# A change to a kernel

A Trainium2 kernel in raw Bass. Each change is traced through the code before it is run; then its result is given, and at the end why.

## The inputs

From the reference program:

~~~python
kernel_name = 'mk_adj_ffn_d1_adj_r2_86e5a4'
~~~

The reference program's inputs, by name, type and shape:

~~~text
x: float32 [512, 128]
adj: int32 [512, 512]
L0_gnn_h_neigh: float32 [512, 128]
L0_gnn_Wq: float32 [128, 128]
L0_gnn_bq: float32 [128]
L0_gnn_Wk: float32 [128, 128]
L0_gnn_bk: float32 [128]
L0_gnn_Wv: float32 [128, 128]
L0_gnn_bv: float32 [128]
L0_gnn_Wo: float32 [128, 128]
L0_gnn_bo: float32 [128]
L0_gnn_E: float32 [2, 128]
L0_ffn_Wr: float32 [128, 8]
L0_ffn_br: float32 [8]
L0_ffn_ln_g: float32 [8, 128]
L0_ffn_ln_b: float32 [8, 128]
L0_ffn_W1: float32 [8, 128, 512]
L0_ffn_b1: float32 [8, 512]
L0_ffn_W2: float32 [8, 512, 128]
L0_ffn_b2: float32 [8, 128]
~~~

## The kernel

This version passes the check below. Parts that the changes do not touch are left out, as marked.

~~~python
from contextlib import ExitStack
import concourse.bass as bass
from concourse import mybir
ALU = mybir.AluOpType
ACT = mybir.ActivationFunctionType
F32 = mybir.dt.float32
F32R = mybir.dt.float32r
BF16 = mybir.dt.bfloat16
I32 = mybir.dt.int32
U32 = mybir.dt.uint32
P = 128
EPS = 1e-5
MASKED = -1e9
LOWEST_MAX = -1e8
TINY = 1e-30
HEAD_ROWS = 32
PARTS = 2
def gnn_ffn_kernel(nc, x, adj, h_neigh, Wq, bq, Wk, bk, Wv, bv, Wo, bo, E, Wr, br, ln_g, ln_b, W1, b1, W2, b2, out):
    T, D = x.shape
    N = h_neigh.shape[0]
    NE, _, F = W1.shape
    NT, NI, FC = T // P, N // P, F // P
    DH = 16
    H = D // DH
    G = 4
    NG = H // G
    HT = 2
    NHALF = NT // HT
    TOK = HT * P
    NU = NHALF * NG
    KROWS = 96
    MAXROW = 4 * DH
    assert D == P and N == 512 and T == 512 and H == 8
    NS_U = HT * G
    NIP = NI // 2
    NX_U = NIP * G
    LEAD = NS_U + 6
    NP_RING = 2 * G
    NXE_RING = 3
    NH_RING = 8
    HALF_E = NE * FC
    C_E1, C_BK, C_BQ, NEARLY = 0, 1, 2, 3
    C_B1, C_G, C_B = NEARLY, NEARLY + NE * FC, NEARLY + NE * FC + NE
    NROWS = NE * FC + 2 * NE
    with ExitStack() as ctx:
        def sb(name, shape, dt):
            return ctx.enter_context(nc.sbuf_tensor(name, shape, dt))
        def sem(name):
            return ctx.enter_context(nc.semaphore(name))
        bank = [ctx.enter_context(nc.psum_tensor(f"bank{i}", [P, 512], F32)) for i in range(8)]
        S_BANK, X_BANK, O_BANK, MISC = [0, 1], [2, 3, 4], [5, 6], 7
        x_sb = sb("x_sb", [P, NT, D], F32)
        adj_sb = sb("adj_sb", [P, NT, N], I32)
        hn_sb = sb("hn_sb", [P, NI, D], F32)
        w_sb = sb("w_sb", [P, 3, D], F32)
        wo_sb = sb("wo_sb", [P, D], F32)
        rows_early = sb("rows_early", [NEARLY, D], F32)
        rows = sb("rows", [NROWS, D], F32)
        bv_bc = sb("bv_bc", [P, D], F32)
        bo_bc = sb("bo_bc", [P, D], F32)
# ... lines 61 to 65 left out
        ident = sb("ident", [P, P], F32)
        identb = sb("identb", [P, P], BF16)
        pick_q = sb("pick_q", [P, PARTS, H, MAXROW], F32R)
        pick_k = sb("pick_k", [P, PARTS, H, MAXROW], F32R)
        half_pow = sb("half_pow", [P, NT], F32)
        euler = sb("euler", [P, HT], F32)
        expert_no = sb("expert_no", [P, NE], F32)
        stats = sb("stats", [P, NT, 6], F32)
# ... lines 74 to 79 left out
        wT = sb("wT", [P, 4, D], F32)
        cols = sb("cols", [P, NEARLY + NROWS], F32)
        msgT = sb("msgT", [P, N], F32)
        q_full = sb("q_full", [P, T], F32)
        q_part = sb("q_part", [P, PARTS, T], F32R)
        k_part = sb("k_part", [P, PARTS, N], F32R)
        QA = sb("QA", [KROWS, H, T], F32R)
        KA = sb("KA", [KROWS, H, N], F32R)
        Va = sb("Va", [P, NI, H, HEAD_ROWS], F32)
        maskb = sb("maskb", [P, NT, N], BF16)
# ... lines 90 to 95 left out
        PT = sb("PT", [P, NP_RING, 512], F32)
# ... lines 97 to 124 left out
        k_full = xe[:, 0:N // TOK, :].rearrange("p a n -> p (a n)")
        xe_part = sb("xe_part", [P, NXE_RING, PARTS, TOK], F32R)
        hid = PT[:, :, 0:TOK]
        acc = sb("acc", [P, 2, NT, D], F32)
        in_hn, in_w, in_wo, in_rows, in_bc, in_adj = (sem(n) for n in ("in_hn", "in_w", "in_wo", "in_rows", "in_bc", "in_adj"))
        in_x = [sem(f"in_x_{half}") for half in range(NHALF)]
        in_early, cols_early_ready, early_done = sem("in_early"), sem("cols_early_ready"), sem("early_done")
        in_adj2, in_bc2 = sem("in_adj2"), sem("in_bc2")
        in_small, in_w1, in_w2 = sem("in_small"), [sem(f"in_w1_{e}") for e in range(NE)], [sem(f"in_w2_{e}") for e in range(NE)]
        ident_ready, pick_zero, pick_ready, const_ready, pool_step = sem("ident_ready"), sem("pick_zero"), sem("pick_ready"), sem("const_ready"), sem("pool_step")
        dve_step, act_step = sem("dve_step"), sem("act_step")
        var1_ready, rstd1_ready, xn1_ready, xn1T_ready = sem("var1_ready"), sem("rstd1_ready"), sem("xn1_ready"), sem("xn1T_ready")
        xT_done, w_done, hT_done, rows_done, wo_done, q_done, k_done, v_done, mT_done = (
            sem(n) for n in ("xT_done", "w_done", "hT_done", "rows_done", "wo_done", "q_done", "k_done", "v_done", "mT_done"))
        wT_ready, cols_ready, msgT_ready, kfull_ready, qpart_ready, kpart_ready = (
            sem(n) for n in ("wT_ready", "cols_ready", "msgT_ready", "kfull_ready", "qpart_ready", "kpart_ready"))
        va_ready, maskb_ready, maskT_ready, woT_ready, xb_ready = (
            sem(n) for n in ("va_ready", "maskb_ready", "maskT_ready", "woT_ready", "xb_ready"))
        maskb2_ready = sem("maskb2_ready")
# ... lines 144 to 155 left out
            sem(n) for n in ("w1hi_ready", "w1part_ready", "xe_ready", "f1_done", "hid_ready", "f2_done", "y_used", "stored"))
        block = ctx.enter_context(nc.Block())
        unit = [(half, g) for half in range(NHALF) for g in range(NG)]
        picks = [(what, pair) for g in range(NG) for what in (0, 1) for pair in (2 * g, 2 * g + 1)]
        picks += [(2, pair) for pair in range(H // 2)]
        PICK_BANK = [4, 6, 3]
        def tile_of(r):
            return r // 2 % HT, 2 * (r // (2 * HT)) + r % 2
        @block.sync
        def _(sp):
            sp.dma_start(x_sb[:, 0:HT, :], x[0:TOK, :].rearrange("(t p) d -> p t d", p=P)).then_inc(in_x[0], 16)
            sp.dma_start(rows_early[C_E1:C_E1 + 1, :], E[1:2, :]).then_inc(in_early, 16)
            sp.dma_start(w_sb[:, 1, :], Wk).then_inc(in_w, 16)
            sp.dma_start(w_sb[:, 0, :], Wq).then_inc(in_w, 16)
            sp.dma_start(adj_sb[:, 0:HT, :], adj[0:TOK, :].rearrange("(t p) n -> p t n", p=P)).then_inc(in_adj, 16)
            sp.dma_start(x_sb[:, HT:NT, :], x[TOK:T, :].rearrange("(t p) d -> p t d", p=P)).then_inc(in_x[1], 16)
            sp.dma_start(adj_sb[:, HT:NT, :], adj[TOK:T, :].rearrange("(t p) n -> p t n", p=P)).then_inc(in_adj2, 16)
            sp.dma_start(wo_sb[:], Wo).then_inc(in_wo, 16)
            for e in range(NE):
                sp.dma_start(w1_sb[:, e, :], W1[e]).then_inc(in_w1[e], 16)
            for u, (half, g) in enumerate(unit):
                sp.wait_ge(nmaxT_ready, u + 1)
                sp.dma_start(QA[MAXROW:MAXROW + PARTS, G * g:G * g + G, half * TOK:(half + 1) * TOK].bitcast(F32),
                             nmaxT[:, u, :]).then_inc(nmax_in, 16)
                if u < NE // 2:
                    for e in (2 * u, 2 * u + 1):
                        sp.dma_start(w2_sb[:, e, :, :], W2[e].rearrange("(c p) d -> p c d", p=P)).then_inc(in_w2[e], 16)
            for half in range(NHALF):
                sp.wait_ge(y_used, NE * (half + 1))
                sp.dma_start(out[half * TOK:(half + 1) * TOK, :].rearrange("(t p) d -> p t d", p=P),
                             acc[:, (NE - 1) % 2, half * HT:(half + 1) * HT, :]).then_inc(stored, 16)
            sp.wait_ge(stored, 16 * NHALF)
        @block.gpsimd
        def _(pool):
            steps = [0]
            def step(ins):
                steps[0] += 1
                ins.then_inc(pool_step, 1)
                pool.wait_ge(pool_step, steps[0])
            step(pool.memset(ident[:], 0.0))
            pool.affine_select(out=ident[:], in_=ident[:], compare_op=ALU.not_equal, fill=1.0, base=0,
                               pattern=[[-1, P]], channel_multiplier=1).then_inc(ident_ready, 1)
            pool.memset(half_pow[:], -0.5)
            pool.memset(euler[:], 2.718281828459045)
            step(pool.memset(identb[:], 0.0))
            pool.affine_select(out=identb[:], in_=identb[:], compare_op=ALU.not_equal, fill=1.0, base=0,
                               pattern=[[-1, P]], channel_multiplier=1).then_inc(ident_ready, 1)
            for half in range(NHALF):
                pool.wait_ge(var1_ready, half + 1)
                pool.tensor_tensor(rstd[:, half * HT:(half + 1) * HT], var_eps[:, half * HT:(half + 1) * HT],
                                   half_pow[:, 0:HT], ALU.pow).then_inc(rstd1_ready, 1)
                pool.wait_ge(rstd1_ready, half + 1)
                pool.memset((KA, QA)[half][MAXROW:KROWS, :, :].bitcast(F32), (1.0, 0.0)[half]).then_inc(const_ready, 1)
                pool.wait_ge(const_ready, half + 1)
            pool.dma_start(bv_bc[:], bv.partition_broadcast(P)).then_inc(in_bc, 16)
            pool.memset(Va[:], 0.0).then_inc(const_ready, 1)
            pool.wait_ge(const_ready, 3)
            pool.memset(Va[:, :, :, DH:DH + 1], 1.0).then_inc(const_ready, 1)
            pool.wait_ge(const_ready, 4)
            pool.dma_start(rows[0:NE * FC, :], b1.rearrange("e (c p) -> (e c) p", p=P)).then_inc(in_rows, 16)
            pool.dma_start(rows[NE * FC:NE * FC + NE, :], ln_g).then_inc(in_rows, 16)
            pool.dma_start(rows[NE * FC + NE:NROWS, :], ln_b).then_inc(in_rows, 16)
            pool.dma_start(bo_bc[:], bo.partition_broadcast(P)).then_inc(in_bc2, 16)
            pool.dma_start(br_bc[:], br.partition_broadcast(P)).then_inc(in_bc2, 16)
            pool.dma_start(wr_sb[:], Wr).then_inc(in_small, 16)
            pool.dma_start(b2_sb[:], b2).then_inc(in_small, 16)
            pool.wait_ge(in_adj2, 16)
            for t in range(HT, NT):
                pool.tensor_scalar(maskb[:, t, :], adj_sb[:, t, :], 0.0, MASKED, ALU.is_equal, ALU.mult).then_inc(maskb2_ready, 1)
            pool.iota(expert_no[:], pattern=[[1, NE]], base=0, channel_multiplier=0,
                      allow_small_or_imprecise_dtypes=True).then_inc(const_ready, 1)
            pool.wait_ge(in_bc2, 32)
            for t in range(NT):
                last = pool.tensor_tensor(xb[:, t, :], x_sb[:, t, :], bo_bc[:], ALU.add)
            last.then_inc(xb_ready, 1)
            def w1_rest(e):
                pool.wait_ge(w1hi_ready, e + 1)
                pool.tensor_tensor(w1_part[:, e, 1, :], w1_sb[:, e, :], w1_part[:, e, 0, :].bitcast(F32),
                                   ALU.subtract).then_inc(w1part_ready, 1)
            for e in range(NE // 2):
                w1_rest(e)
            for half in range(NHALF):
                ts = slice(half * HT, (half + 1) * HT)
                pool.wait_ge(vw_ready, half + 1)
                pool.tensor_tensor(rvw[:, ts, :].rearrange("p t k -> p (t k)"), vw[:, ts, :].rearrange("p t k -> p (t k)"),
                                   half_pow[:], ALU.pow).then_inc(rvw_ready, 1)
                pool.wait_ge(gap_ready, half + 1)
                pool.tensor_tensor(egap[:, ts], euler[:], gap[:, ts], ALU.pow).then_inc(egap_ready, 1)
                if half == 0:
                    for e in range(NE // 2, NE):
                        w1_rest(e)
        @block.tensor
        def _(pe):
            misc_uses = [(cols_early_ready, 1)]
            pe.wait_ge(ident_ready, 1)
            pe.wait_ge(in_hn, 16)
            for i in range(NI):
                last = pe.transpose(bank[2][:, i * P:(i + 1) * P], hn_sb[:, i, :], ident[:])
            last.then_inc(hT_done, 1)
            pe.wait_ge(in_early, 16 * NEARLY)
            pe.transpose(bank[MISC][:, 0:NEARLY], rows_early[:], ident[0:NEARLY, 0:NEARLY]).then_inc(early_done, 1)
            pe.wait_ge(in_w, 48)
            for k in range(3):
                last = pe.transpose(bank[1][:, k * P:(k + 1) * P], w_sb[:, k, :], ident[:])
            last.then_inc(w_done, 1)
            def transpose_xn1(half):
                pe.wait_ge(xn1_ready, half + 1)
                if half == 1:
                    pe.wait_ge(msgT_ready, 1)
                for k in range(HT):
                    last = pe.transpose(bank[(0, 2)[half]][:, k * P:(k + 1) * P], xn1[:, half * HT + k, :], ident[:])
                last.then_inc(xT_done, 1)
            def project_q(half):
                pe.wait_ge(xn1T_ready, half + 1)
                b = bank[(3, 2)[half]][:, half * TOK:(half + 1) * TOK]
                pe.matmul(b, wT[:, 0, :], xn1T[:, half * TOK:(half + 1) * TOK], start=True, stop=True).then_inc(q_done, 1)
            def project_v():
                for i in range(NI):
                    last = pe.matmul(bank[5][:, i * P:(i + 1) * P], msgT[:, i * P:(i + 1) * P], wT[:, 2, :], start=True, stop=True)
                last.then_inc(v_done, 1)
            transpose_xn1(0)
            pe.wait_ge(wT_ready, 1)
            pe.wait_ge(msgT_ready, 1)
            pe.matmul(bank[4][:], wT[:, 1, :], msgT[:], start=True, stop=True).then_inc(k_done, 1)
            project_q(0)
            def pick(n):
                what, pair = picks[n]
                half = max(what - 1, 0)
                at = slice(0, N) if what == 0 else slice(half * TOK, (half + 1) * TOK)
                src, pick_w = (k_part, pick_k) if what == 0 else (q_part, pick_q)
                if what == 0:
                    pe.wait_ge(kpart_ready, 1)
                else:
                    pe.wait_ge(qpart_ready, half + 1)
                pe.wait_ge(pick_ready, 2 * PARTS)
                if n >= len(PICK_BANK):
                    pe.wait_ge(heads_ready, 2 * (n - len(PICK_BANK) + 1))
                b = bank[PICK_BANK[n % len(PICK_BANK)]]
                for part in range(PARTS):
                    last = pe.matmul(b[:, at], pick_w[:, part, 2 * pair:2 * pair + 2, :].rearrange("p a r -> p (a r)"),
                                     src[:, part, at], start=(part == 0), stop=(part == PARTS - 1))
                last.then_inc(picked, 1)
            def score(n):
                u, r = n // NS_U, n % NS_U
                half, g = unit[u]
                t, j = tile_of(r)
                t += half * HT
                if t % HT == 0:
                    pe.wait_ge(heads_ready, 2 * picks.index((1 + half, (G * g + j) // 2)) + 1 + j % 2)
                if n >= 2:
                    pe.wait_ge(s_used, n - 1)
                pe.matmul(bank[S_BANK[n % 2]][:], QA[:, G * g + j, t * P:(t + 1) * P], KA[:, G * g + j, :],
                          start=True, stop=True).then_inc(s_done, 1)
            def transpose_maxima(u):
                pe.wait_ge(nmax_ready, u + 1)
                misc_free()
                for t in range(HT):
                    last = pe.transpose(bank[MISC][0:PARTS * G, t * P:(t + 1) * P],
                                        nmax_part[:, u, t, :, :].bitcast(F32).rearrange("p a b -> p (a b)"), ident[:])
                last.then_inc(nmaxT_done, 1)
                misc_uses.append((nmaxT_ready, u + 1))
            def misc_free():
                if misc_uses:
                    pe.wait_ge(*misc_uses[-1])
# ... lines 320 to 353 left out
            def transpose_output(u):
                pe.wait_ge(o_ready, u + 1)
                misc_free()
                for t in range(HT):
                    last = pe.transpose(bank[MISC][:, t * P:(t + 1) * P], O_sb[:, u, t * P:(t + 1) * P], ident[:])
                last.then_inc(oT_done, 1)
                misc_uses.append((onat_ready, u + 1))
            def transpose_normalised(half):
                misc_free()
                for t in range(HT):
                    last = pe.transpose(bank[MISC][:, t * P:(t + 1) * P],
                                        o_nat[:, half, t, :, :].rearrange("p h d -> p (h d)"), ident[:])
                last.then_inc(onatT_done, 1)
                misc_uses.append((onatT_ready, half + 1))
            def project(half):
                misc_free()
                for t in range(HT):
                    last = pe.matmul(bank[MISC][:, t * P:(t + 1) * P], o_natT[:, half, t * P:(t + 1) * P], wT[:, 3, :],
                                     start=True, stop=True)
                last.then_inc(proj_done, 1)
                misc_uses.append((x2_ready, half + 1))
            def transpose_xn2(half):
                pe.wait_ge(xn2_ready, half + 1)
                misc_free()
                for t in range(HT):
                    last = pe.transpose(bank[MISC][:, t * P:(t + 1) * P], xn2[:, half * HT + t, :], ident[:])
                last.then_inc(xn2T_done, 1)
                misc_uses.append((xn2T_ready, half + 1))
            def route(half):
                pe.wait_ge(in_small, 32)
                misc_free()
                for t in range(HT):
                    last = pe.matmul(bank[MISC][:, t * NE:(t + 1) * NE], xn2T[:, half, t * P:(t + 1) * P], wr_sb[:],
                                     start=True, stop=True)
                last.then_inc(logits_done, 1)
                misc_uses.append((logits_used, half + 1))
            def transpose_weights(half):
                pe.wait_ge(wexp_ready, half + 1)
                misc_free()
                for t in range(HT):
                    last = pe.transpose(bank[MISC][0:NE, t * P:(t + 1) * P], wexp[:, half * HT + t, :], ident[:])
                last.then_inc(wexpT_done, 1)
                misc_uses.append((wexpT_ready, half + 1))
            def output_bias(half):
                misc_free()
                for t in range(HT):
                    last = pe.matmul(bank[MISC][:, t * P:(t + 1) * P], wexpT[:, half, t * P:(t + 1) * P], b2_sb[:],
                                     start=True, stop=True)
                last.then_inc(b2_done, 1)
                misc_uses.append((acc0_ready, half + 1))
# ... lines 404 to 431 left out
            def transpose_masks(half):
                pe.wait_ge(ident_ready, 2)
                if half == 0:
                    pe.wait_ge(maskb_ready, HT)
                else:
                    pe.wait_ge(maskb2_ready, HT)
                misc_free()
                b = bank[MISC][:].bitcast(BF16)
                for i in range(NI):
                    for k in range(HT):
                        last = pe.transpose(b[:, i * TOK + k * P:i * TOK + (k + 1) * P],
                                            maskb[:, half * HT + k, i * P:(i + 1) * P], identb[:])
                last.then_inc(mT_done, 1)
                misc_uses.append((maskT_ready, half + 1))
            pick(0)
            pick(1)
            pick(2)
            pe.wait_ge(const_ready, 2)
            for n in range(G):
                score(n)
            pick(3)
            project_v()
            for n in range(G, NS_U):
                score(n)
                pick(n)
            transpose_xn1(1)
            transpose_masks(0)
            project_q(1)
            pe.wait_ge(in_rows, 16 * 3)
            pe.wait_ge(in_wo, 16)
            misc_free()
            pe.transpose(bank[MISC][:, 0:NROWS], rows[:], ident[0:NROWS, 0:NROWS])
            pe.transpose(bank[MISC][:, P:2 * P], wo_sb[:], ident[:]).then_inc(rows_done, 1)
            misc_uses.append((woT_ready, 1))
            for n in range(NS_U, NS_U + 2):
# ... lines 467 to 497 left out
        def _(act):
            steps = [0]
            act.dma_start(hn_sb[:], h_neigh.rearrange("(i p) d -> p i d", p=P)).then_inc(in_hn, 16)
            act.dma_start(rows_early[C_BK:C_BK + 1, :], bk.rearrange("(a d) -> a d", a=1)).then_inc(in_early, 16)
            act.dma_start(rows_early[C_BQ:C_BQ + 1, :], bq.rearrange("(a d) -> a d", a=1)).then_inc(in_early, 16)
            act.dma_start(w_sb[:, 2, :], Wv).then_inc(in_w, 16)
            act.wait_ge(early_done, 1)
            act.activation(cols[:, 0:NEARLY], bank[MISC][:, 0:NEARLY], ACT.Copy).then_inc(cols_early_ready, 1)
            act.wait_ge(cols_early_ready, 1)
            act.wait_ge(hT_done, 1)
            act.activation(msgT[:], bank[2][:], ACT.Identity, bias=cols[:, C_E1:C_E1 + 1]).then_inc(msgT_ready, 1)
            act.wait_ge(w_done, 1)
            act.activation(wT[:, 0:3, :].rearrange("p a d -> p (a d)"), bank[1][:, 0:3 * P], ACT.Copy).then_inc(wT_ready, 1)
            act.wait_ge(k_done, 1)
            act.activation(k_full[:], bank[4][:], ACT.Identity, bias=cols[:, C_BK:C_BK + 1]).then_inc(kfull_ready, 1)
            def heads(n):
                what, pair = picks[n]
                at = slice(0, N) if what == 0 else slice((what - 1) * TOK, what * TOK)
                act.wait_ge(picked, n + 1)
                for a in range(2):
                    act.activation((QA if what else KA)[0:MAXROW, 2 * pair + a, at],
                                   bank[PICK_BANK[n % len(PICK_BANK)]][64 * a:64 * (a + 1), at], ACT.Copy).then_inc(heads_ready, 1)
            for n in range(H):
                heads(n)
            act.wait_ge(xT_done, 2)
            act.activation(xn1T[:, TOK:T], bank[2][:, 0:TOK], ACT.Copy).then_inc(xn1T_ready, 1)
            def masks(half):
                act.wait_ge(mT_done, half + 1)
                act.activation(maskT[:, :, half * TOK:(half + 1) * TOK], bank[MISC][:].bitcast(BF16).rearrange("p (i t) -> p i t", i=NI),
                               ACT.Copy).then_inc(maskT_ready, 1)
# ... lines 528 to 532 left out
            def maxima(u):
                act.wait_ge(nmaxT_done, u + 1)
                act.activation(nmaxT[:, u, :], bank[MISC][0:PARTS * G, 0:TOK], ACT.Copy).then_inc(nmaxT_ready, 1)
            def exponential(n):
                act.wait_ge(st_done, n + 1)
                if n >= NP_RING:
                    act.wait_ge(pv_done, n // G - 1)
                act.activation(PT[:, n % NP_RING, :], bank[X_BANK[n % len(X_BANK)]][:], ACT.Exp).then_inc(exp_done, 1)
            def output(u):
                act.wait_ge(pv_done, NIP * (u + 1))
                act.activation(O_sb[:, u, :], bank[O_BANK[u % 2]][:, 0:TOK], ACT.Copy).then_inc(o_ready, 1)
            def w1_rounded(e):
                act.wait_ge(in_w1[e], 16)
                act.activation(w1_part[:, e, 0, :], w1_sb[:, e, :], ACT.Copy).then_inc(w1hi_ready, 1)
            def from_misc(done, dst, ready, half, rows_=P):
                act.wait_ge(done, half + 1)
                act.activation(dst, bank[MISC][0:rows_, 0:TOK], ACT.Copy).then_inc(ready, 1)
# ... lines 550 to 583 left out
        def _(dve):
            steps = [0]
            def step(ins):
                steps[0] += 1
                ins.then_inc(dve_step, 1)
                dve.wait_ge(dve_step, steps[0])
            def first_norm(half):
                ts = range(half * HT, (half + 1) * HT)
                dve.wait_ge(in_x[half], 16)
                for t in ts:
                    last = dve.bn_stats(stats[:, t, :], x_sb[:, t, :])
                step(last)
                for t in ts:
                    last = dve.bn_aggr(mv[:, t, :], stats[:, t, :])
                step(last)
                dve.tensor_scalar(var_eps[:, half * HT:(half + 1) * HT], mv[:, half * HT:(half + 1) * HT, 1], EPS, None,
                                  ALU.add).then_inc(var1_ready, 1)
            def first_norm_b(half):
                dve.wait_ge(rstd1_ready, half + 1)
                for t in range(half * HT, (half + 1) * HT):
                    last = dve.tensor_scalar(xn1[:, t, :], x_sb[:, t, :], mv[:, t, 0:1], rstd[:, t:t + 1], ALU.subtract, ALU.mult)
                last.then_inc(xn1_ready, 1)
            def queries(half):
                at = slice(half * TOK, (half + 1) * TOK)
                dve.wait_ge(q_done, half + 1)
                step(dve.tensor_scalar(q_full[:, at], bank[(3, 2)[half]][:, at], cols[:, C_BQ:C_BQ + 1], float(DH) ** -0.5,
                                       ALU.add, ALU.mult))
                step(dve.tensor_copy(q_part[:, 0, at], q_full[:, at]))
                dve.tensor_tensor(q_part[:, 1, at], q_full[:, at], q_part[:, 0, at].bitcast(F32), ALU.subtract).then_inc(qpart_ready, 1)
            dve.memset(pick_q[:].bitcast(F32), 0.0).then_inc(pick_zero, 1)
            dve.memset(pick_k[:].bitcast(F32), 0.0).then_inc(pick_zero, 1)
            first_norm(0)
            dve.wait_ge(pick_zero, 2)
            dve.wait_ge(ident_ready, 1)
            head_rows = ident[:].rearrange("p (h d) -> p h d", d=DH).unsqueeze(2).broadcast_to([P, H, 2, DH])
            for part in range(PARTS):
                q_cols = pick_q[:, part, :, :].rearrange("p h (c r d) -> p h c r d", c=2, d=DH)[:, :, part, :, :]
                k_cols = pick_k[:, part, :, :].rearrange("p h (r c d) -> p h r c d", c=2, d=DH)[:, :, :, part, :]
                dve.tensor_copy(q_cols, head_rows).then_inc(pick_ready, 1)
                dve.tensor_copy(k_cols, head_rows).then_inc(pick_ready, 1)
            first_norm_b(0)
            dve.wait_ge(xT_done, 1)
            dve.tensor_copy(xn1T[:, 0:TOK], bank[0][:, 0:TOK]).then_inc(xn1T_ready, 1)
            first_norm(1)
            dve.wait_ge(kfull_ready, 1)
            step(dve.tensor_copy(k_part[:, 0, :], k_full[:]))
            dve.tensor_tensor(k_part[:, 1, :], k_full[:], k_part[:, 0, :].bitcast(F32), ALU.subtract).then_inc(kpart_ready, 1)
            dve.wait_ge(cols_early_ready, 1)
            queries(0)
            dve.wait_ge(in_adj, 16)
            for t in range(HT):
                dve.tensor_scalar(maskb[:, t, :], adj_sb[:, t, :], 0.0, MASKED, ALU.is_equal, ALU.mult).then_inc(maskb_ready, 1)
            first_norm_b(1)
            def values():
                dve.wait_ge(v_done, 1)
                dve.wait_ge(in_bc, 16)
                dve.wait_ge(const_ready, 4)
                for i in range(NI):
                    last = dve.tensor_tensor(Va[:, i, :, 0:DH], bank[5][:, i * P:(i + 1) * P].rearrange("p (h d) -> p h d", d=DH),
                                             bv_bc[:].rearrange("p (h d) -> p h d", d=DH), ALU.add)
                last.then_inc(va_ready, 1)
            def maximum(n):
                u, r = n // NS_U, n % NS_U
                t, j = tile_of(r)
                if n == 0:
                    dve.wait_ge(maskb_ready, HT)
                if n == NG * NS_U:
                    dve.wait_ge(maskb2_ready, HT)
                dve.wait_ge(s_done, n + 1)
                dve.tensor_tensor_reduce(out=junk[:, n % 2, :], in0=bank[S_BANK[n % 2]][:],
                                         in1=maskb[:, unit[u][0] * HT + t, :], scale=1.0, scalar=-3e38,
                                         op0=ALU.add, op1=ALU.max, accum_out=mx[:, u, t * G + j:t * G + j + 1]).then_inc(s_used, 1)
            def negative_maxima(u):
                dve.wait_ge(s_used, NS_U * (u + 1))
                nm = nmax[:, u, :].rearrange("p (t j) -> p t j", j=G)
                step(dve.tensor_scalar(nmax[:, u, :], mx[:, u, :], LOWEST_MAX, -1.0, ALU.max, ALU.mult))
                step(dve.tensor_copy(nmax_part[:, u, :, 0, :], nm))
                dve.tensor_tensor(nmax_part[:, u, :, 1, :], nm, nmax_part[:, u, :, 0, :].bitcast(F32),
                                  ALU.subtract).then_inc(nmax_ready, 1)
            def normalise(u):
                half, g = unit[u]
                dve.wait_ge(oT_done, u + 1)
                o = bank[MISC][:, 0:TOK].rearrange("p (t j r) -> p t j r", t=HT, j=G)
                d = den[:, u, :].rearrange("p (t j) -> p t j", j=G)
                step(dve.tensor_scalar(d, o[:, :, :, DH], TINY, None, ALU.max))
                step(dve.reciprocal(rden[:, u, :], den[:, u, :]))
                for t in range(HT):
                    r = rden[:, u, t * G:(t + 1) * G].unsqueeze(2).broadcast_to([P, G, DH])
                    last = dve.tensor_tensor(o_nat[:, half, t, G * g:G * g + G, :], o[:, t, :, 0:DH], r, ALU.mult)
                last.then_inc(onat_ready, 1)
# ... lines 674 to 688 left out
            def second_norms_b(half):
                ts = slice(half * HT, (half + 1) * HT)
                dve.wait_ge(rvw_ready, half + 1)
                for t in range(half * HT, (half + 1) * HT):
                    last = dve.tensor_scalar(xn2[:, t, :], x2[:, t, :], mv2[:, t, 0:1], rvw[:, t, 1:2], ALU.subtract, ALU.mult)
                last.then_inc(xn2_ready, 1)
                step(dve.tensor_tensor(sw[:, ts], vw[:, ts, 1], rvw[:, ts, 1], ALU.mult))
                step(dve.tensor_tensor(sdb[:, ts], sw[:, ts], rvw[:, ts, 0], ALU.mult))
# ... lines 697 to 714 left out
            def router_b(half):
                ts, tiles = slice(half * HT, (half + 1) * HT), range(half * HT, (half + 1) * HT)
                dve.wait_ge(egap_ready, half + 1)
                step(dve.tensor_scalar(dgap[:, ts], egap[:, ts], 1.0, None, ALU.add))
                step(dve.reciprocal(wtop[:, ts, 0], dgap[:, ts]))
                step(dve.tensor_tensor(wtop[:, ts, 1], wtop[:, ts, 0], egap[:, ts], ALU.mult))
                dve.wait_ge(const_ready, 5)
                for t in tiles:
                    dve.tensor_scalar(wfirst[:, t, :], expert_no[:], top_no[:, t, 0:1], wtop[:, t, 0:1], ALU.is_equal, ALU.mult)
                    last = dve.tensor_scalar(wsecond[:, t, :], expert_no[:], top_no[:, t, 1:2], wtop[:, t, 1:2], ALU.is_equal, ALU.mult)
                step(last)
                dve.tensor_tensor(wexp[:, ts, :], wfirst[:, ts, :], wsecond[:, ts, :], ALU.add).then_inc(wexp_ready, 1)
            def start_sum(half):
                ts = slice(half * HT, (half + 1) * HT)
                dve.wait_ge(b2_done, half + 1)
                dve.tensor_tensor(acc[:, 1, ts, :], bank[MISC][:, 0:TOK].rearrange("p (t d) -> p t d", d=D), x2[:, ts, :],
                                  ALU.add).then_inc(acc0_ready, 1)
                dve.wait_ge(acc0_ready, half + 1)
            def expert_in(m):
                half, e = m // NE, m % NE
                if e == 0:
                    dve.wait_ge(cols_ready, 1)
                    dve.wait_ge(xn2T_ready, half + 1)
                if m >= NXE_RING:
                    dve.wait_ge(f1_done, FC * (m - NXE_RING + 1))
                z = m % NXE_RING
                step(dve.tensor_scalar(xe[:, z, :], xn2T[:, half, :], cols[:, C_G + e:C_G + e + 1], cols[:, C_B + e:C_B + e + 1],
                                       ALU.mult, ALU.add))
                step(dve.tensor_copy(xe_part[:, z, 0, :], xe[:, z, :]))
                dve.tensor_tensor(xe_part[:, z, 1, :], xe[:, z, :], xe_part[:, z, 0, :].bitcast(F32), ALU.subtract).then_inc(xe_ready, 1)
            def add_expert(m):
                half, e = m // NE, m % NE
                if e == 0:
                    dve.wait_ge(wexp_ready, half + 1)
                dve.wait_ge(f2_done, FC * (m + 1))
                for k in range(HT):
                    t = half * HT + k
                    last = dve.scalar_tensor_tensor(out=acc[:, e % 2, t, :], in0=bank[S_BANK[m % 2]][:, k * P:(k + 1) * P],
                                                    scalar=wexp[:, t, e:e + 1], in1=acc[:, 1 - e % 2, t, :],
                                                    op0=ALU.mult, op1=ALU.add)
                last.then_inc(y_used, 1)
                dve.wait_ge(y_used, m + 1)
# ... lines 757 to 791 left out
_INS = ['x', 'adj', 'L0_gnn_h_neigh', 'L0_gnn_Wq', 'L0_gnn_bq', 'L0_gnn_Wk', 'L0_gnn_bk', 'L0_gnn_Wv', 'L0_gnn_bv',
        'L0_gnn_Wo', 'L0_gnn_bo', 'L0_gnn_E', 'L0_ffn_Wr', 'L0_ffn_br', 'L0_ffn_ln_g', 'L0_ffn_ln_b', 'L0_ffn_W1',
        'L0_ffn_b1', 'L0_ffn_W2', 'L0_ffn_b2']
_OUTS = [((512, 128), 'float32')]
def kernel(**inputs):
# ... lines 797 to 802 left out
    for name in _INS:
        a = _np.ascontiguousarray(inputs[name])
        arrays[f"in_{name}_dram"] = a
        args.append(nc.dram_tensor(f"in_{name}_dram", a.shape, _mybir.dt.from_np(a.dtype), kind="ExternalInput").ap())
    for i, (shape, dtype) in enumerate(_OUTS):
        dt = _mybir.dt.from_np(_np.dtype(dtype))
        args.append(nc.dram_tensor(f"out_{i}_dram", shape, dt, kind="ExternalOutput").ap())
# ... lines 810 to 814 left out
~~~

## The check

Each version is built for the chip and then run in the instruction-level simulator with its race detector on. The run must end, and the outputs must be finite and agree with the reference within bounds. A version can fail by a data race, a semaphore race, a deadlock, NaN or inf, wrong values, a read of memory that it has not written, or a refusal by the build. The simulator fills memory that was never written with NaN and refuses most reads of bytes that still belong to an earlier tile.

## Change 1, to the kernel above

~~~diff
--- before.py
+++ after.py
@@ -30,6 +30,7 @@
     NU = NHALF * NG
     KROWS = 96
     MAXROW = 4 * DH
+    WARM0, WARM1, WARM2 = 6, 0, 0
     assert D == P and N == 512 and T == 512 and H == 8
     NS_U = HT * G
     NIP = NI // 2
@@ -54,7 +55,8 @@
         hn_sb = sb("hn_sb", [P, NI, D], F32)
         w_sb = sb("w_sb", [P, 3, D], F32)
         wo_sb = sb("wo_sb", [P, D], F32)
-        rows_early = sb("rows_early", [NEARLY, D], F32)
+        row_e1 = sb("row_e1", [1, D], F32)
+        rows_qk = sb("rows_qk", [2, D], F32)
         rows = sb("rows", [NROWS, D], F32)
         bv_bc = sb("bv_bc", [P, D], F32)
         bo_bc = sb("bo_bc", [P, D], F32)
@@ -67,6 +69,8 @@
         identb = sb("identb", [P, P], BF16)
         pick_q = sb("pick_q", [P, PARTS, H, MAXROW], F32R)
         pick_k = sb("pick_k", [P, PARTS, H, MAXROW], F32R)
+        warm = sb("warm", [P, 512], BF16)
+        scrap = sb("scrap", [P, 1], F32)
         half_pow = sb("half_pow", [P, NT], F32)
         euler = sb("euler", [P, HT], F32)
         expert_no = sb("expert_no", [P, NE], F32)
@@ -80,7 +84,7 @@
         wT = sb("wT", [P, 4, D], F32)
         cols = sb("cols", [P, NEARLY + NROWS], F32)
         msgT = sb("msgT", [P, N], F32)
-        q_full = sb("q_full", [P, T], F32)
+        q_full = sb("q_full", [P, TOK], F32)
         q_part = sb("q_part", [P, PARTS, T], F32R)
         k_part = sb("k_part", [P, PARTS, N], F32R)
         QA = sb("QA", [KROWS, H, T], F32R)
@@ -126,9 +130,14 @@
         xe_part = sb("xe_part", [P, NXE_RING, PARTS, TOK], F32R)
         hid = PT[:, :, 0:TOK]
         acc = sb("acc", [P, 2, NT, D], F32)
-        in_hn, in_w, in_wo, in_rows, in_bc, in_adj = (sem(n) for n in ("in_hn", "in_w", "in_wo", "in_rows", "in_bc", "in_adj"))
+        in_hn, in_wo, in_rows, in_bc, in_adj = (sem(n) for n in ("in_hn", "in_wo", "in_rows", "in_bc", "in_adj"))
         in_x = [sem(f"in_x_{half}") for half in range(NHALF)]
-        in_early, cols_early_ready, early_done = sem("in_early"), sem("cols_early_ready"), sem("early_done")
+        in_e1, in_bias_rows, in_wk, in_wq, in_wv = (sem(n) for n in ("in_e1", "in_bias_rows", "in_wk", "in_wq", "in_wv"))
+        e1_ready, cols_early_ready, early_done = sem("e1_ready"), sem("cols_early_ready"), sem("early_done")
+        wq_done, wk_done, wv_done, wqT_ready, wkT_ready, wvT_ready, khi_ready = (
+            sem(n) for n in ("wq_done", "wk_done", "wv_done", "wqT_ready", "wkT_ready", "wvT_ready", "khi_ready"))
+        va_const_ready, expert_no_ready, warm_ready, half_pow_ready = (
+            sem(n) for n in ("va_const_ready", "expert_no_ready", "warm_ready", "half_pow_ready"))
         in_adj2, in_bc2 = sem("in_adj2"), sem("in_bc2")
         in_small, in_w1, in_w2 = sem("in_small"), [sem(f"in_w1_{e}") for e in range(NE)], [sem(f"in_w2_{e}") for e in range(NE)]
         ident_ready, pick_zero, pick_ready, const_ready, pool_step = sem("ident_ready"), sem("pick_zero"), sem("pick_ready"), sem("const_ready"), sem("pool_step")
@@ -156,7 +165,7 @@
             sem(n) for n in ("w1hi_ready", "w1part_ready", "xe_ready", "f1_done", "hid_ready", "f2_done", "y_used", "stored"))
         block = ctx.enter_context(nc.Block())
         unit = [(half, g) for half in range(NHALF) for g in range(NG)]
-        picks = [(what, pair) for g in range(NG) for what in (0, 1) for pair in (2 * g, 2 * g + 1)]
+        picks = [(what, pair) for pair in range(H // 2) for what in (0, 1)]
         picks += [(2, pair) for pair in range(H // 2)]
         PICK_BANK = [4, 6, 3]
         def tile_of(r):
@@ -164,13 +173,17 @@
         @block.sync
         def _(sp):
             sp.dma_start(x_sb[:, 0:HT, :], x[0:TOK, :].rearrange("(t p) d -> p t d", p=P)).then_inc(in_x[0], 16)
-            sp.dma_start(rows_early[C_E1:C_E1 + 1, :], E[1:2, :]).then_inc(in_early, 16)
-            sp.dma_start(w_sb[:, 1, :], Wk).then_inc(in_w, 16)
-            sp.dma_start(w_sb[:, 0, :], Wq).then_inc(in_w, 16)
+            sp.dma_start(w_sb[:, 1, :], Wk).then_inc(in_wk, 16)
+            sp.dma_start(rows_qk[0:1, :], bk.rearrange("(a d) -> a d", a=1)).then_inc(in_bias_rows, 16)
+            sp.dma_start(rows_qk[1:2, :], bq.rearrange("(a d) -> a d", a=1)).then_inc(in_bias_rows, 16)
             sp.dma_start(adj_sb[:, 0:HT, :], adj[0:TOK, :].rearrange("(t p) n -> p t n", p=P)).then_inc(in_adj, 16)
-            sp.dma_start(x_sb[:, HT:NT, :], x[TOK:T, :].rearrange("(t p) d -> p t d", p=P)).then_inc(in_x[1], 16)
+            sp.dma_start(w_sb[:, 2, :], Wv).then_inc(in_wv, 16)
             sp.dma_start(adj_sb[:, HT:NT, :], adj[TOK:T, :].rearrange("(t p) n -> p t n", p=P)).then_inc(in_adj2, 16)
+            sp.dma_start(bv_bc[:], bv.partition_broadcast(P)).then_inc(in_bc, 16)
             sp.dma_start(wo_sb[:], Wo).then_inc(in_wo, 16)
+            sp.dma_start(rows[0:NE * FC, :], b1.rearrange("e (c p) -> (e c) p", p=P)).then_inc(in_rows, 16)
+            sp.dma_start(rows[NE * FC:NE * FC + NE, :], ln_g).then_inc(in_rows, 16)
+            sp.dma_start(rows[NE * FC + NE:NROWS, :], ln_b).then_inc(in_rows, 16)
             for e in range(NE):
                 sp.dma_start(w1_sb[:, e, :], W1[e]).then_inc(in_w1[e], 16)
             for u, (half, g) in enumerate(unit):
@@ -192,38 +205,46 @@
                 steps[0] += 1
                 ins.then_inc(pool_step, 1)
                 pool.wait_ge(pool_step, steps[0])
+            pool.dma_start(row_e1[:], E[1:2, :]).then_inc(in_e1, 16)
             step(pool.memset(ident[:], 0.0))
             pool.affine_select(out=ident[:], in_=ident[:], compare_op=ALU.not_equal, fill=1.0, base=0,
                                pattern=[[-1, P]], channel_multiplier=1).then_inc(ident_ready, 1)
             pool.memset(half_pow[:], -0.5)
-            pool.memset(euler[:], 2.718281828459045)
-            step(pool.memset(identb[:], 0.0))
-            pool.affine_select(out=identb[:], in_=identb[:], compare_op=ALU.not_equal, fill=1.0, base=0,
-                               pattern=[[-1, P]], channel_multiplier=1).then_inc(ident_ready, 1)
-            for half in range(NHALF):
+            step(pool.memset(euler[:], 2.718281828459045))
+            def rest_rows(dst, value):
+                rest[0] += 1
+                pool.memset(dst.bitcast(F32), value).then_inc(const_ready, 1)
+            def first_rstd(half):
+                pool.wait_ge(const_ready, rest[0])
                 pool.wait_ge(var1_ready, half + 1)
                 pool.tensor_tensor(rstd[:, half * HT:(half + 1) * HT], var_eps[:, half * HT:(half + 1) * HT],
                                    half_pow[:, 0:HT], ALU.pow).then_inc(rstd1_ready, 1)
                 pool.wait_ge(rstd1_ready, half + 1)
-                pool.memset((KA, QA)[half][MAXROW:KROWS, :, :].bitcast(F32), (1.0, 0.0)[half]).then_inc(const_ready, 1)
-                pool.wait_ge(const_ready, half + 1)
-            pool.dma_start(bv_bc[:], bv.partition_broadcast(P)).then_inc(in_bc, 16)
-            pool.memset(Va[:], 0.0).then_inc(const_ready, 1)
-            pool.wait_ge(const_ready, 3)
-            pool.memset(Va[:, :, :, DH:DH + 1], 1.0).then_inc(const_ready, 1)
-            pool.wait_ge(const_ready, 4)
-            pool.dma_start(rows[0:NE * FC, :], b1.rearrange("e (c p) -> (e c) p", p=P)).then_inc(in_rows, 16)
-            pool.dma_start(rows[NE * FC:NE * FC + NE, :], ln_g).then_inc(in_rows, 16)
-            pool.dma_start(rows[NE * FC + NE:NROWS, :], ln_b).then_inc(in_rows, 16)
+            rest = [0]
+            rest_rows(QA[MAXROW:KROWS, 0:G, 0:TOK], 0.0)
+            first_rstd(0)
+            rest_rows(KA[MAXROW:KROWS, 0:G, :], 1.0)
+            first_rstd(1)
+            rest_rows(QA[MAXROW:KROWS, G:H, 0:TOK], 0.0)
+            rest_rows(KA[MAXROW:KROWS, G:H, :], 1.0)
+            pool.wait_ge(const_ready, rest[0])
+            step(pool.memset(identb[:], 0.0))
+            pool.affine_select(out=identb[:], in_=identb[:], compare_op=ALU.not_equal, fill=1.0, base=0,
+                               pattern=[[-1, P]], channel_multiplier=1).then_inc(ident_ready, 1)
+            step(pool.memset(Va[:], 0.0))
+            pool.memset(Va[:, :, :, DH:DH + 1], 1.0).then_inc(va_const_ready, 1)
+            pool.wait_ge(va_const_ready, 1)
+            rest_rows(QA[MAXROW:KROWS, :, TOK:T], 0.0)
+            pool.wait_ge(const_ready, rest[0])
+            pool.wait_ge(in_adj2, 16)
+            for t in range(HT, NT):
+                pool.tensor_scalar(maskb[:, t, :], adj_sb[:, t, :], 0.0, MASKED, ALU.is_equal, ALU.mult).then_inc(maskb2_ready, 1)
+            pool.iota(expert_no[:], pattern=[[1, NE]], base=0, channel_multiplier=0,
+                      allow_small_or_imprecise_dtypes=True).then_inc(expert_no_ready, 1)
             pool.dma_start(bo_bc[:], bo.partition_broadcast(P)).then_inc(in_bc2, 16)
             pool.dma_start(br_bc[:], br.partition_broadcast(P)).then_inc(in_bc2, 16)
             pool.dma_start(wr_sb[:], Wr).then_inc(in_small, 16)
             pool.dma_start(b2_sb[:], b2).then_inc(in_small, 16)
-            pool.wait_ge(in_adj2, 16)
-            for t in range(HT, NT):
-                pool.tensor_scalar(maskb[:, t, :], adj_sb[:, t, :], 0.0, MASKED, ALU.is_equal, ALU.mult).then_inc(maskb2_ready, 1)
-            pool.iota(expert_no[:], pattern=[[1, NE]], base=0, channel_multiplier=0,
-                      allow_small_or_imprecise_dtypes=True).then_inc(const_ready, 1)
             pool.wait_ge(in_bc2, 32)
             for t in range(NT):
                 last = pool.tensor_tensor(xb[:, t, :], x_sb[:, t, :], bo_bc[:], ALU.add)
@@ -247,17 +268,22 @@
         @block.tensor
         def _(pe):
             misc_uses = [(cols_early_ready, 1)]
+            def keep_warm(times):
+                for _ in range(times):
+                    pe.matmul(bank[5][:], warm[:, 0:P], warm[:], start=True, stop=True)
+            pe.wait_ge(warm_ready, 1)
+            keep_warm(WARM0)
             pe.wait_ge(ident_ready, 1)
             pe.wait_ge(in_hn, 16)
             for i in range(NI):
                 last = pe.transpose(bank[2][:, i * P:(i + 1) * P], hn_sb[:, i, :], ident[:])
             last.then_inc(hT_done, 1)
-            pe.wait_ge(in_early, 16 * NEARLY)
-            pe.transpose(bank[MISC][:, 0:NEARLY], rows_early[:], ident[0:NEARLY, 0:NEARLY]).then_inc(early_done, 1)
-            pe.wait_ge(in_w, 48)
-            for k in range(3):
-                last = pe.transpose(bank[1][:, k * P:(k + 1) * P], w_sb[:, k, :], ident[:])
-            last.then_inc(w_done, 1)
+            pe.wait_ge(in_e1, 16)
+            pe.transpose(bank[MISC][:, C_E1:C_E1 + 1], row_e1[:], ident[0:1, 0:1]).then_inc(early_done, 1)
+            pe.wait_ge(in_wk, 16)
+            pe.transpose(bank[1][:, P:2 * P], w_sb[:, 1, :], ident[:]).then_inc(wk_done, 1)
+            pe.wait_ge(in_wq, 16)
+            pe.transpose(bank[6][:, 0:P], w_sb[:, 0, :], ident[:]).then_inc(wq_done, 1)
             def transpose_xn1(half):
                 pe.wait_ge(xn1_ready, half + 1)
                 if half == 1:
@@ -267,17 +293,28 @@
                 last.then_inc(xT_done, 1)
             def project_q(half):
                 pe.wait_ge(xn1T_ready, half + 1)
+                pe.wait_ge(wqT_ready, 1)
                 b = bank[(3, 2)[half]][:, half * TOK:(half + 1) * TOK]
                 pe.matmul(b, wT[:, 0, :], xn1T[:, half * TOK:(half + 1) * TOK], start=True, stop=True).then_inc(q_done, 1)
+            def transpose_wv():
+                pe.wait_ge(in_wv, 16)
+                pe.wait_ge(wqT_ready, 1)
+                pe.transpose(bank[6][:, 0:P], w_sb[:, 2, :], ident[:]).then_inc(wv_done, 1)
             def project_v():
+                pe.wait_ge(wvT_ready, 1)
                 for i in range(NI):
                     last = pe.matmul(bank[5][:, i * P:(i + 1) * P], msgT[:, i * P:(i + 1) * P], wT[:, 2, :], start=True, stop=True)
                 last.then_inc(v_done, 1)
             transpose_xn1(0)
-            pe.wait_ge(wT_ready, 1)
+            pe.wait_ge(in_bias_rows, 32)
+            pe.wait_ge(e1_ready, 1)
+            pe.transpose(bank[MISC][:, C_BK:C_BQ + 1], rows_qk[:], ident[0:2, 0:2]).then_inc(early_done, 1)
+            pe.wait_ge(wkT_ready, 1)
             pe.wait_ge(msgT_ready, 1)
             pe.matmul(bank[4][:], wT[:, 1, :], msgT[:], start=True, stop=True).then_inc(k_done, 1)
             project_q(0)
+            transpose_wv()
+            keep_warm(WARM1)
             def pick(n):
                 what, pair = picks[n]
                 half = max(what - 1, 0)
@@ -288,6 +325,8 @@
                 else:
                     pe.wait_ge(qpart_ready, half + 1)
                 pe.wait_ge(pick_ready, 2 * PARTS)
+                if n == 1:
+                    pe.wait_ge(wvT_ready, 1)
                 if n >= len(PICK_BANK):
                     pe.wait_ge(heads_ready, 2 * (n - len(PICK_BANK) + 1))
                 b = bank[PICK_BANK[n % len(PICK_BANK)]]
@@ -300,6 +339,10 @@
                 half, g = unit[u]
                 t, j = tile_of(r)
                 t += half * HT
+                if n == NS_U:
+                    pe.wait_ge(const_ready, 4)
+                if n == NG * NS_U:
+                    pe.wait_ge(const_ready, 5)
                 if t % HT == 0:
                     pe.wait_ge(heads_ready, 2 * picks.index((1 + half, (G * g + j) // 2)) + 1 + j % 2)
                 if n >= 2:
@@ -445,15 +488,13 @@
                 misc_uses.append((maskT_ready, half + 1))
             pick(0)
             pick(1)
-            pick(2)
+            keep_warm(WARM2)
             pe.wait_ge(const_ready, 2)
-            for n in range(G):
+            for n in range(NS_U):
                 score(n)
-            pick(3)
+                if n < H - 2:
+                    pick(n + 2)
             project_v()
-            for n in range(G, NS_U):
-                score(n)
-                pick(n)
             transpose_xn1(1)
             transpose_masks(0)
             project_q(1)
@@ -498,18 +539,25 @@
         def _(act):
             steps = [0]
             act.dma_start(hn_sb[:], h_neigh.rearrange("(i p) d -> p i d", p=P)).then_inc(in_hn, 16)
-            act.dma_start(rows_early[C_BK:C_BK + 1, :], bk.rearrange("(a d) -> a d", a=1)).then_inc(in_early, 16)
-            act.dma_start(rows_early[C_BQ:C_BQ + 1, :], bq.rearrange("(a d) -> a d", a=1)).then_inc(in_early, 16)
-            act.dma_start(w_sb[:, 2, :], Wv).then_inc(in_w, 16)
+            act.dma_start(w_sb[:, 0, :], Wq).then_inc(in_wq, 16)
+            act.dma_start(x_sb[:, HT:NT, :], x[TOK:T, :].rearrange("(t p) d -> p t d", p=P)).then_inc(in_x[1], 16)
+            act.wait_ge(warm_ready, 1)
+            act.activation(scrap[:], warm[:, 0:1], ACT.Exp)
             act.wait_ge(early_done, 1)
-            act.activation(cols[:, 0:NEARLY], bank[MISC][:, 0:NEARLY], ACT.Copy).then_inc(cols_early_ready, 1)
-            act.wait_ge(cols_early_ready, 1)
+            act.activation(cols[:, C_E1:C_E1 + 1], bank[MISC][:, C_E1:C_E1 + 1], ACT.Copy).then_inc(e1_ready, 1)
+            act.wait_ge(e1_ready, 1)
             act.wait_ge(hT_done, 1)
             act.activation(msgT[:], bank[2][:], ACT.Identity, bias=cols[:, C_E1:C_E1 + 1]).then_inc(msgT_ready, 1)
-            act.wait_ge(w_done, 1)
-            act.activation(wT[:, 0:3, :].rearrange("p a d -> p (a d)"), bank[1][:, 0:3 * P], ACT.Copy).then_inc(wT_ready, 1)
+            act.wait_ge(wk_done, 1)
+            act.activation(wT[:, 1, :], bank[1][:, P:2 * P], ACT.Copy).then_inc(wkT_ready, 1)
+            act.wait_ge(early_done, 2)
+            act.activation(cols[:, C_BK:C_BQ + 1], bank[MISC][:, C_BK:C_BQ + 1], ACT.Copy).then_inc(cols_early_ready, 1)
+            act.wait_ge(cols_early_ready, 1)
             act.wait_ge(k_done, 1)
+            act.activation(k_part[:, 0, :], bank[4][:], ACT.Identity, bias=cols[:, C_BK:C_BK + 1]).then_inc(khi_ready, 1)
             act.activation(k_full[:], bank[4][:], ACT.Identity, bias=cols[:, C_BK:C_BK + 1]).then_inc(kfull_ready, 1)
+            act.wait_ge(wv_done, 1)
+            act.activation(wT[:, 2, :], bank[6][:, 0:P], ACT.Copy).then_inc(wvT_ready, 1)
             def heads(n):
                 what, pair = picks[n]
                 at = slice(0, N) if what == 0 else slice((what - 1) * TOK, what * TOK)
@@ -606,10 +654,11 @@
             def queries(half):
                 at = slice(half * TOK, (half + 1) * TOK)
                 dve.wait_ge(q_done, half + 1)
-                step(dve.tensor_scalar(q_full[:, at], bank[(3, 2)[half]][:, at], cols[:, C_BQ:C_BQ + 1], float(DH) ** -0.5,
+                step(dve.tensor_scalar(q_full[:], bank[(3, 2)[half]][:, at], cols[:, C_BQ:C_BQ + 1], float(DH) ** -0.5,
                                        ALU.add, ALU.mult))
-                step(dve.tensor_copy(q_part[:, 0, at], q_full[:, at]))
-                dve.tensor_tensor(q_part[:, 1, at], q_full[:, at], q_part[:, 0, at].bitcast(F32), ALU.subtract).then_inc(qpart_ready, 1)
+                step(dve.tensor_copy(q_part[:, 0, at], q_full[:]))
+                dve.tensor_tensor(q_part[:, 1, at], q_full[:], q_part[:, 0, at].bitcast(F32), ALU.subtract).then_inc(qpart_ready, 1)
+            dve.memset(warm[:], 0.0).then_inc(warm_ready, 1)
             dve.memset(pick_q[:].bitcast(F32), 0.0).then_inc(pick_zero, 1)
             dve.memset(pick_k[:].bitcast(F32), 0.0).then_inc(pick_zero, 1)
             first_norm(0)
@@ -622,14 +671,16 @@
                 dve.tensor_copy(q_cols, head_rows).then_inc(pick_ready, 1)
                 dve.tensor_copy(k_cols, head_rows).then_inc(pick_ready, 1)
             first_norm_b(0)
+            dve.wait_ge(wq_done, 1)
+            dve.tensor_copy(wT[:, 0, :], bank[6][:, 0:P]).then_inc(wqT_ready, 1)
             dve.wait_ge(xT_done, 1)
             dve.tensor_copy(xn1T[:, 0:TOK], bank[0][:, 0:TOK]).then_inc(xn1T_ready, 1)
             first_norm(1)
-            dve.wait_ge(kfull_ready, 1)
-            step(dve.tensor_copy(k_part[:, 0, :], k_full[:]))
-            dve.tensor_tensor(k_part[:, 1, :], k_full[:], k_part[:, 0, :].bitcast(F32), ALU.subtract).then_inc(kpart_ready, 1)
             dve.wait_ge(cols_early_ready, 1)
             queries(0)
+            dve.wait_ge(khi_ready, 1)
+            dve.wait_ge(kfull_ready, 1)
+            dve.tensor_tensor(k_part[:, 1, :], k_full[:], k_part[:, 0, :].bitcast(F32), ALU.subtract).then_inc(kpart_ready, 1)
             dve.wait_ge(in_adj, 16)
             for t in range(HT):
                 dve.tensor_scalar(maskb[:, t, :], adj_sb[:, t, :], 0.0, MASKED, ALU.is_equal, ALU.mult).then_inc(maskb_ready, 1)
@@ -637,7 +688,7 @@
             def values():
                 dve.wait_ge(v_done, 1)
                 dve.wait_ge(in_bc, 16)
-                dve.wait_ge(const_ready, 4)
+                dve.wait_ge(va_const_ready, 1)
                 for i in range(NI):
                     last = dve.tensor_tensor(Va[:, i, :, 0:DH], bank[5][:, i * P:(i + 1) * P].rearrange("p (h d) -> p h d", d=DH),
                                              bv_bc[:].rearrange("p (h d) -> p h d", d=DH), ALU.add)
@@ -718,7 +769,7 @@
                 step(dve.tensor_scalar(dgap[:, ts], egap[:, ts], 1.0, None, ALU.add))
                 step(dve.reciprocal(wtop[:, ts, 0], dgap[:, ts]))
                 step(dve.tensor_tensor(wtop[:, ts, 1], wtop[:, ts, 0], egap[:, ts], ALU.mult))
-                dve.wait_ge(const_ready, 5)
+                dve.wait_ge(expert_no_ready, 1)
                 for t in tiles:
                     dve.tensor_scalar(wfirst[:, t, :], expert_no[:], top_no[:, t, 0:1], wtop[:, t, 0:1], ALU.is_equal, ALU.mult)
                     last = dve.tensor_scalar(wsecond[:, t, :], expert_no[:], top_no[:, t, 1:2], wtop[:, t, 1:2], ALU.is_equal, ALU.mult)
~~~

### Trace

1. The diff, in order.
   - Constants `WARM0, WARM1, WARM2 = 6, 0, 0`. `rows_early` becomes `row_e1` [1,D] and `rows_qk` [2,D]. `warm` and `scrap` are new. `q_full` shrinks to [P,TOK].
   - Semaphores: `in_w` and `in_early` are split per transfer. New are `e1_ready`, the per-weight done/ready ones, `khi_ready`, `va_const_ready`, `expert_no_ready`, `warm_ready` and an unused `half_pow_ready`.
   - `picks` alternates key and query per pair.
   - SP: DMAs reordered; bias rows, Wv, `bv_bc` and `rows` join it.
   - Pool: E row DMA; constant rows of QA/KA written in five pieces counted by `const_ready`; `identb`, Va, masks and iota move.
   - PE: warm matmuls into bank 5, Wk into bank 1, Wq then Wv into bank 6, two transposes into bank 7, new `const_ready` waits, scores and picks interleaved, `project_v` after all eight scores.
   - ACT: two DMAs, a dummy Exp, separate copies, `k_part[:, 0, :]` written there.
   - DVE: warm memset, Wq copy, queries before the key remainder, new wait names.

2. Early rows in bank 7. PE transposes `row_e1` to column 0 after `in_e1` 16; ACT copies it and raises `e1_ready`. Could the second transpose hit bank 7 while ACT reads it? PE has `pe.wait_ge(e1_ready, 1)` first. `in_bias_rows` is waited at 32, the full total of its two DMAs, so partial counts cannot satisfy it. `rows_qk` row 0 is bk and row 1 is bq, landing in columns 1 and 2, which match C_BK and C_BQ. ACT reads them after `early_done` 2. The next bank 7 user calls `misc_free`, which waits on `cols_early_ready`. Closed.

3. Bank 6 carries Wq, Wv and then pick(1).
   - Wq is read by DVE, then `wqT_ready`; `transpose_wv` waits for it.
   - Wv is read by ACT, then `wvT_ready`; pick(1), whose bank is `PICK_BANK[1]` = 6, has `if n == 1: pe.wait_ge(wvT_ready, 1)`.
   - `project_q` waits `wqT_ready` and `project_v` waits `wvT_ready`, so each wT slice is written before use.

4. Other banks.
   - Bank 1: ACT reads Wk and raises `wkT_ready`, which PE waits on before the key matmul, so before score(1).
   - Bank 0: DVE reads xn1; `project_q(0)` waits `xn1T_ready` 1 before score(0).
   - Bank 4: ACT reads it twice. pick(0) waits `kpart_ready`, raised after DVE waited on both `khi_ready` and `kfull_ready`.
   - Bank 3: `queries(0)` reads it. pick(2) follows pick(1), which waited `qpart_ready` 1.
   - Bank 5: only PE writes it before `project_v`. The PSUM page of the Trainium skill says matmuls' PSUM writes land in issue order. The warm matmuls and `project_v` use `start=True` there, so the zeros from warming do not remain in the sum.

5. Does the start-up chain wait on itself? PE gives hT, e1, Wk and Wq without needing DVE beyond `warm_ready`, DVE's first instruction. DVE `first_norm(0)` needs x; Pool's `first_rstd(0)` needs `const_ready` 1, its own memset, and `var1_ready` 1. DVE then gives xn1, takes `wq_done` (already issued ahead of `transpose_xn1(0)`), and takes xT. ACT's waits are e1, hT, Wk, `early_done` 2, `k_done`, `wv_done`, in the same order as PE's issues. `first_norm(1)` needs `in_x[1]`, issued by ACT ahead of any wait. No cycle.

6. `const_ready` by number. QA group 0 half 0 gives 1, KA group 0 gives 2, QA group 1 half 0 gives 3, KA group 1 gives 4, QA half 1 gives 5. Scores 0..7 use group 0, half 0, behind wait 2. Score 8 (`NS_U`) waits 4. Score 16 (`NG * NS_U`) is half 1 and waits 5. The KA memset giving 2 precedes `first_rstd(1)`'s wait on DVE, so PE is not held by it. The DMA of maxima into QA rows 64:66 follows those scores through `nmaxT_ready`, hence the zero fill. DVE's former waits of 4 and 5 are now `va_const_ready` and `expert_no_ready`, each raised by the instruction that writes the last bytes.

7. The Pool page warns that successive Pool instructions are not a barrier between cores. `half_pow` is a memset without its own increment, read in `first_rstd`. Each core fills its own 16 partitions and later reads those same ones, so there is no cross-core read. `step(pool.memset(euler[:], ...))` and the waits on `const_ready` stand between as well. `ident`, `identb` and Va each have a step between their two writes.

8. Interleaving. picks 0..7 are (0,0),(1,0),(0,1),(1,1),(0,2),(1,2),(0,3),(1,3). PE runs pick 0, pick 1, score 0, pick 2, score 1, pick 3, score 2, pick 4, score 3, pick 5, score 4, pick 6, score 5, pick 7, scores 6 and 7.
   - Score 0 needs `heads_ready` 2*1+1 = 3, from heads(1). Its KA pair came at 2.
   - Score 4 is t=0, j=2, needing 2*3+1 = 7; pick 3 is earlier. KA pair 1 is counts 5 and 6.
   - pick 7 needs 10, heads 0..4; pick 4 is earlier.
   - Score 8 needs 2*5+1 = 11.
   The index lookup adapts to the new order.

9. `project_v` now follows score 7, which waits `s_used` 7-1 = 6, maxima 0..5. Could DVE sit in `values()` on `v_done` before maximum(5)? That would lock. The call order of `values()` and `maximum` is in the left-out end of the DVE block, and no hunk alters it; this cannot be settled from the printed lines. The old order had `project_v` after score 3, so only a call of `values()` between early maxima would bite.

10. Reuse of `q_full`. `queries(1)` overwrites what the last subtraction of `queries(0)` read. It waits `q_done` 2, and PE issued that after pick(1), which waited `qpart_ready` 1. Closed.

11. `k_part[:, 0, :]` in F32R by ACT, with the remainder taken by DVE as `k_full` minus that rounded value: the sum is preserved. DVE waits for both semaphores. `xb` reads `x_sb` half 1: Pool waited `var1_ready` 2, which follows `in_x[1]`.

12. New operands. `warm` is BF16, [P,128] by [P,512], into one full bank. The Exp into `scrap` reads `warm` after `warm_ready`, and `scrap` is not read in the printed lines. The bv broadcast from SP is a plain DMA. SBUF grows by about half a KiB net per partition, and the total cannot be formed.

13. Weighing. No unordered access or unwritten read was found. The riskiest new access is pick(1) into bank 6 after Wv, closed by `pe.wait_ge(wvT_ready, 1)`. The residual doubt is the unseen place of `values()` against the later `project_v`, which would be a deadlock. The forecast is a pass.

Verdict before the run: it passes the check (chance of passing: 80 in 100).

### Result

The version passed the check.

## Why change 1 passed

A near version failed with a data race:

~~~text
PsumBankConflict: PSUM bank conflict (core 0): PE WRITE(bank7) and the earlier Activation READ(bank7) both use PSUM bank 7, partitions 0-31, and nothing orders them: the earlier instruction is Activation instruction #5 and engine PE is only synchronized with Activation instructions through #0.
Prior Instruction I-1181 : ACT Activation wait:S[early_done]>=1 out=[dt.float32@cols_set:[[51, 128], [1, 1]]] in=[dt.float32@bank7_set:[[512, 128], [1, 1]], 0, 1, 0] func=ActivationFunctionType.Copy  update:S[e1_ready]++1
[cut]
~~~

From that version to this one:

~~~diff
--- before.py
+++ after.py
@@ -308,4 +308,5 @@
             transpose_xn1(0)
             pe.wait_ge(in_bias_rows, 32)
+            pe.wait_ge(e1_ready, 1)
             pe.transpose(bank[MISC][:, C_BK:C_BQ + 1], rows_qk[:], ident[0:2, 0:2]).then_inc(early_done, 1)
             pe.wait_ge(wkT_ready, 1)
~~~

The easiest place to break is bank 7 at start-up. The old code made one transpose of `rows_early` there and ACT read it once. The change splits this: PE writes column `C_E1`, ACT copies it to `cols`, and PE then writes columns `C_BK:C_BQ + 1` of the same bank.

The line that keeps it right is `pe.wait_ge(e1_ready, 1)`, the only line by which the near version differs. Without it, PE's waits between the two transposes are `in_wk`, `in_wq` and `in_bias_rows` (DMAs) and `xn1_ready` (DVE). None of them follows ACT's copy: on the printed lines DVE has not yet waited on ACT at that point.

The message names that pair: the later PE WRITE(bank7) and ACT's Copy I-1181, which waits `early_done` >= 1 and raises `e1_ready`. PE was synchronized with ACT only through #0, and the copy is #5.

The columns are disjoint, which does not help. The rule, in the message and in the Trainium skill's PSUM page, goes by bank and 32-partition quadrant: two engines must not access one at the same time. That page reports a hardware error and mostly wrong data for a colliding read; this kernel's near version on a chip is not run.

The later users of bank 7 in the printed lines are held by `misc_free`, starting from `(cols_early_ready, 1)`.

The trace in hindsight. The forecast was right. Step 2 decided it: it asked whether the second transpose could hit bank 7 during ACT's read and closed this with `pe.wait_ge(e1_ready, 1)`, the line the near version lacks.

Step 5 is false in "in the same order as PE's issues": ACT waits for `early_done` 1 before `hT_done`, while PE issues the hT transposes before the e1 one. No cycle follows, since PE needs no ACT result between those two. Step 1 is also false in "split per transfer": the bk and bq rows share `in_bias_rows`, as step 2 says.

Step 9 rested on left-out lines, the call order of `values()` and `maximum`. The result settles that doubt: there is no deadlock. Step 12's untotalled SBUF space is settled too, as the build accepted it.

The last step ranked bank 6 as riskiest; the near version's run shows the bank 7 wait is essential.

To carry over. When one PSUM transpose with one read is split into two writes with another engine's read between them, check that the second write waits for that read, even if the columns differ, because the conflict goes by bank and quadrant.
